# A change to a kernel

A Trainium2 kernel in Tile for eight cores. Each change is traced through the code before it is run; then its result is given, and at the end why.

## The inputs

From the reference program:

~~~python
kernel_name = 'mk_cond_seq_d1_seqx_r4_a1ac83'
~~~

The reference program's inputs, by name, type and shape, before any split over the cores:

~~~text
x: bfloat16 [8, 512, 256]
cond_1024: bfloat16 [8, 256]
L0_cond_ln1_w: bfloat16 [256]
L0_cond_ln1_b: bfloat16 [256]
L0_cond_ln2_w: bfloat16 [256]
L0_cond_ln2_b: bfloat16 [256]
L0_cond_wq: bfloat16 [256, 256]
L0_cond_bq: bfloat16 [256]
L0_cond_wk: bfloat16 [256, 256]
L0_cond_bk: bfloat16 [256]
L0_cond_wv: bfloat16 [256, 256]
L0_cond_bv: bfloat16 [256]
L0_cond_wo: bfloat16 [256, 256]
L0_cond_bo: bfloat16 [256]
L0_cond_wt_attn: bfloat16 [256, 512]
L0_cond_bt_attn: bfloat16 [512]
L0_cond_wt_ffn: bfloat16 [256, 512]
L0_cond_bt_ffn: bfloat16 [512]
L0_cond_w1: bfloat16 [256, 1024]
L0_cond_b1: bfloat16 [1024]
L0_cond_w2: bfloat16 [1024, 256]
L0_cond_b2: bfloat16 [256]
~~~

## The kernel

This version passes the check below.

~~~python
import numpy as np
from contextlib import ExitStack
from concourse import bass, mybir, masks
from concourse.libnrt import PhysicalAddress, logical_to_physical_core_id
from concourse.kernels.custom_comms.operand import get_peer_info
DT = mybir.dt
BF = DT.bfloat16
F32 = DT.float32
AF = mybir.ActivationFunctionType
OP = mybir.AluOpType
AX = mybir.AxisListType
ET = mybir.EngineType
P = "L0_cond_"
EPS = 1e-5
def input_shard_spec():
    return {
        "x": (("core_a", "core_b", "hbm"), None, None),
        "cond_1024": (("core_a", "core_b", "hbm"), None),
    }
def chip_cores(arm):
    base = arm.logical - arm.logical % 8
    return arm.logical % 8, [
        PhysicalAddress.from_phys(logical_to_physical_core_id(base + r, arm.node_id_4), node_id=arm.node_id_4)
        for r in range(8)
    ]
def kernel(tc, ins, outs):
    nc = tc.nc
    out = outs[0]
    W = {k[len(P):]: v for k, v in ins.items() if k.startswith(P)}
    with ExitStack() as es:
        const = es.enter_context(tc.sbuf_pool(name="const", bufs=1))
        work = es.enter_context(tc.sbuf_pool(name="work", bufs=2))
        ppool = es.enter_context(tc.sbuf_pool(name="ppool", bufs=14))
        pS = es.enter_context(tc.psum_pool(name="pS", bufs=2))
        pE = es.enter_context(tc.psum_pool(name="pE", bufs=3))
        pO = es.enter_context(tc.psum_pool(name="pO", bufs=1))
        every = const.tile([128, 8, 4, 256], BF, name="every")
        def row(ap, n):
            return ap[:].rearrange("(a b) -> a b", b=n)
        def wide(nm, c, d):
            t = const.tile([128, c, d], BF, name="w_" + nm)
            return t, W[nm][:, :].rearrange("(c p) d -> p c d", p=128)
        x = const.tile([128, 4, 256], BF, name="x")
        crows = const.tile([2, 128], BF, name="crows")
        rows = const.tile([8, 128], BF, name="rows")
        rows2 = const.tile([18, 128], BF, name="rows2")
        qkrows = const.tile([8, 128], BF, name="qkrows")
        b1rows = const.tile([8, 128], BF, name="b1rows")
        brow = const.tile([1, 256], BF, name="brow")
        b2b = const.tile([128, 256], BF, name="b2b")
        rowoff = {}
        for base, lst in ((2, (("ln1_w", 2), ("ln1_b", 2), ("bt_attn", 4))),
                          (10, (("ln2_w", 2), ("ln2_b", 2), ("bt_ffn", 4), ("b1", 8), ("bv", 2)))):
            for nm, k in lst:
                rowoff[nm] = (base, k)
                base += k
        def load_row(eng, nm):
            o, k = rowoff[nm]
            t, o = (rows, o - 2) if o < 10 else (rows2, o - 10)
            eng.dma_start(out=t[o:o + k, :], in_=row(W[nm], 128))
        def load_qk(eng, i, nm):
            eng.dma_start(
                out=qkrows[4 * i:4 * i + 4, :].rearrange("g (j e) -> g j e", e=32)[:, :, 1:17],
                in_=W[nm][:].rearrange("(g j e) -> g j e", g=4, e=16))
        wta, wta_d = wide("wt_attn", 2, 512)
        w_q, wq_d = wide("wq", 2, 256)
        w_k, wk_d = wide("wk", 2, 256)
        wv, wv_d = wide("wv", 2, 256)
        wo, wo_d = wide("wo", 2, 256)
        wtf, wtf_d = wide("wt_ffn", 2, 512)
        w1, w1_d = wide("w1", 2, 1024)
        w2, w2_d = wide("w2", 8, 256)
        dummy = const.tile([128, 512], BF, name="dummy")
        nc.vector.memset(dummy[:], 0.0)
        nc.vector.memset(qkrows[:], 0.0)
        epsc = const.tile([128, 1], F32, name="epsc")
        nc.vector.memset(epsc[:], EPS)
        xsrc = ins["x"][0, :, :].rearrange("(p t) d -> p t d", t=4)
        nc.sync.dma_start(out=x[:, 0:2, :], in_=xsrc[:, 0:2, :])
        nc.scalar.dma_start(out=x[:, 2:4, :], in_=xsrc[:, 2:4, :])
        nc.gpsimd.dma_start(out=w_k[:], in_=wk_d)
        nc.sync.dma_start(out=crows[:], in_=ins["cond_1024"][0, :].rearrange("(a b) -> a b", b=128))
        nc.scalar.dma_start(out=wta[:], in_=wta_d)
        load_row(nc.sync, "bt_attn")
        load_row(nc.sync, "ln1_w")
        load_row(nc.sync, "ln1_b")
        nc.gpsimd.dma_start(out=w_q[:], in_=wq_d)
        nc.scalar.preload_act_table_set("natural_log_exp_and_others")
        ident = const.tile([128, 128], BF, name="ident")
        masks.make_identity(nc, ident[:])
        load_qk(nc.gpsimd, 1, "bk")
        load_qk(nc.gpsimd, 0, "bq")
        kadd = const.tile([128, 4], F32, name="kadd")
        nc.gpsimd.memset(kadd[:], 0.0)
        for j in range(4):
            nc.gpsimd.memset(kadd[32 * j:32 * j + 1, :], 1.0)
        wqp = const.tile([128, 2, 16, 32], BF, name="wqp")
        wkp = const.tile([128, 2, 16, 32], BF, name="wkp")
        nc.vector.memset(wkp[:], 0.0)
        nc.vector.memset(wqp[:], 0.0)
        ones = const.tile([1, 128], BF, name="ones")
        nc.vector.memset(ones[:], 1.0)
        for c in range(2):
            nc.gpsimd.tensor_copy(wkp[:, c, :, 1:17], w_k[:, c, :].rearrange("p (h e) -> p h e", e=16))
        for c in range(2):
            nc.gpsimd.tensor_copy(wqp[:, c, :, 1:17], w_q[:, c, :].rearrange("p (h e) -> p h e", e=16))
        nms = []
        for i in range(4):
            t = const.tile([128, 4, 32], BF, name=f"nm{i}")
            nc.gpsimd.memset(t[:], 0.0)
            nms.append(t)
        vaug = const.tile([128, 4, 16, 17], BF, name="vaug")
        nc.gpsimd.memset(vaug[:, :, :, 16:17], 1.0)
        cc = es.enter_context(tc.collective(replica_groups=[list(range(8))], shared_outs=[every[:]], sems=4))
        nc.sync.dma_start(out=wv[:], in_=wv_d)
        for nm in ("bt_ffn", "ln2_w", "ln2_b", "bv", "b1"):
            load_row(nc.sync, nm)
        nc.sync.dma_start(out=wtf[:], in_=wtf_d)
        nc.sync.dma_start(out=wo[:], in_=wo_d)
        nc.sync.dma_start(out=brow[:], in_=row(W["bo"], 256))
        nc.sync.dma_start(out=w1[:], in_=w1_d)
        nc.sync.dma_start(out=w2[:], in_=w2_d)
        nc.sync.dma_start(out=b1rows[:], in_=row(W["b1"], 128))
        nc.sync.dma_start(out=b2b[:], in_=W["b2"][:].partition_broadcast(128))
        vec = const.tile([128, 28], F32, name="vec")
        vecb = const.tile([128, 28], BF, name="vecb")
        qkb = const.tile([128, 8], F32, name="qkb")
        def col(nm):
            o, k = rowoff[nm]
            return vec[:, o:o + k]
        def modvec_pe(wt, nm, ps=None):
            if ps is None:
                ps = pE.tile([128, 4], F32, name="ps_t" + nm, tag="E")
            for j in range(4):
                for c in range(2):
                    nc.tensor.matmul(ps[:, j:j + 1], wt[:, c, j * 128:(j + 1) * 128], vecb[:, c:c + 1], start=(c == 0), stop=(c == 1))
            return ps
        def modvec_dve(ps, btname, wname, bname, nm):
            u = const.tile([128, 4], F32, name="u" + nm)
            nc.vector.tensor_add(u[:], ps[:, 0:4], col(btname))
            A = const.tile([128, 2], F32, name="A" + nm)
            B = const.tile([128, 2], F32, name="B" + nm)
            nc.vector.scalar_tensor_tensor(A[:], u[:, 2:4], 1.0, col(wname), op0=OP.add, op1=OP.mult)
            nc.vector.scalar_tensor_tensor(B[:], u[:, 2:4], 1.0, col(bname), op0=OP.add, op1=OP.mult)
            nc.vector.tensor_add(B[:], B[:], u[:, 0:2])
            return A, B
        es.enter_context(tc.manual_schedule(engines={ET.PE, ET.Activation, ET.DVE}))
        OM = pO.tile([128, 512], F32, name="OM")
        def warm_e(n):
            for _ in range(n):
                ps = pE.tile([128, 512], F32, name="E", tag="E")
                nc.tensor.matmul(ps[:], dummy[:, 0:128], dummy[:], start=True, stop=True)
        def warm(n):
            for _ in range(n):
                S = pS.tile([128, 2, 512], F32, name="S", tag="S")
                nc.tensor.matmul(S[:, 0, :], dummy[:, 0:128], dummy[:], start=True, stop=True)
        z = const.tile([128, 4, 256], BF, name="z")
        st = const.tile([128, 4, 6], F32, name="st1")
        mv = const.tile([128, 4, 2], F32, name="mv1")
        rs = const.tile([128, 4], F32, name="rs1")
        warm(7)
        ps_c = pE.tile([128, 2], BF, name="ps_c", tag="E")
        nc.tensor.transpose(ps_c[:], crows[:, :], ident[0:2, 0:2])
        nc.scalar.copy(vecb[:, 0:2], ps_c[:])
        ps1 = modvec_pe(wta, "1")
        warm(2)
        ps_r = pE.tile([128, 8], BF, name="ps_r", tag="E")
        nc.tensor.transpose(ps_r[:], rows[:, :], ident[0:8, 0:8])
        warm(2)
        for t in range(4):
            nc.vector.bn_stats(st[:, t, :], x[:, t, :])
        for t in range(4):
            nc.vector.bn_aggr(mv[:, t, :], st[:, t, :])
        nc.scalar.activation(rs[:], mv[:, :, 1], AF.Ln, bias=epsc[:, 0:1])
        nc.scalar.activation(rs[:], rs[:], AF.Exp, scale=-0.5)
        nc.vector.tensor_copy(vec[:, 2:10], ps_r[:])
        A1, B1 = modvec_dve(ps1, "bt_attn", "ln1_w", "ln1_b", "1")
        for t in range(4):
            nc.vector.tensor_scalar(z[:, t, :], x[:, t, :], mv[:, t, 0:1], rs[:, t:t + 1], op0=OP.subtract, op1=OP.mult)
        ps_q = pE.tile([128, 512], BF, name="ps_q", tag="E")
        nc.tensor.transpose(ps_q[:, 0:8], qkrows[:, :], ident[0:8, 0:8])
        nc.scalar.copy(qkb[:, 0:4], ps_q[:, 0:4])
        xnT = const.tile([128, 2, 512], BF, name="xnT")
        zT = [pE.tile([128, 512], BF, name=f"zT{c}", tag="E") for c in range(2)]
        for t in range(4):
            for c in range(2):
                nc.tensor.transpose(zT[c][:, t * 128:(t + 1) * 128], z[:, t, c * 128:(c + 1) * 128], ident[:])
        nc.vector.tensor_scalar(xnT[:, 0, :], zT[0][:], A1[:, 0:1], B1[:, 0:1], op0=OP.mult, op1=OP.add)
        nc.scalar.activation(xnT[:, 1, :], zT[1][:], AF.Identity, bias=B1[:, 1:2], scale=A1[:, 1:2])
        nc.vector.tensor_add(qkb[:, 4:8], ps_q[:, 4:8], kadd[:])
        warm(3)
        qT = [const.tile([128, 512], BF, name=f"qT{i}") for i in range(4)]
        kT = [const.tile([128, 512], BF, name=f"kT{i}") for i in range(4)]
        def proj(which, hg, eng, t0=0, t1=4):
            wp, lst, off = (wqp, qT, 0) if which == "q" else (wkp, kT, 4)
            ts_ = slice(t0 * 128, t1 * 128)
            ps = pE.tile([128, 512], F32, name="ps_qk", tag="E")
            for c in range(2):
                nc.tensor.matmul(ps[:, ts_], wp[:, c, 4 * hg:4 * hg + 4, :].rearrange("p h e -> p (h e)"), xnT[:, c, ts_], start=(c == 0), stop=(c == 1))
            bias = qkb[:, off + hg:off + hg + 1]
            if eng == "v":
                nc.vector.tensor_scalar_add(lst[hg][:, ts_], ps[:, ts_], bias)
            else:
                nc.scalar.activation(lst[hg][:, ts_], ps[:, ts_], AF.Identity, bias=bias)
        def vproj(half):
            ps = pE.tile([128, 2, 256], F32, name="ps_v", tag="E")
            for i in range(2):
                kt = 2 * half + i
                for c in range(2):
                    nc.tensor.matmul(ps[:, i, :], xnT[:, c, kt * 128:(kt + 1) * 128], wv[:, c, :], start=(c == 0), stop=(c == 1))
            nc.scalar.copy(vaug[:, 2 * half:2 * half + 2, :, 0:16], ps[:].rearrange("p k (h e) -> p k h e", e=16))
        proj("k", 0, "a")
        proj("q", 0, "v", 0, 1)
        proj("k", 1, "a")
        proj("q", 1, "v", 0, 1)
        xb = const.tile([128, 4, 256], F32, name="xb")
        L = {}
        def late1():
            ps = OM[:, 0:9].bitcast(BF)
            nc.tensor.transpose(ps, rows2[:, :], ident[0:18, 0:18])
            nc.scalar.copy(vecb[:, 10:28], ps)
            nc.scalar.copy(vec[:, 10:28], ps)
        def late2():
            modvec_pe(wtf, "2", OM[:, 0:4])
        def late3():
            L["AB2"] = modvec_dve(OM[:, 0:4], "bt_ffn", "ln2_w", "ln2_b", "2")
            L["A2s"] = const.tile([128, 2], F32, name="A2s")
            nc.gpsimd.tensor_scalar_mul(L["A2s"][:], L["AB2"][0][:], 1.0 / 16)
        def late4():
            ps = OM[:, 0:256]
            o = rowoff["bv"][0]
            for c in range(2):
                nc.tensor.matmul(ps, vecb[:, o + c:o + c + 1].to_broadcast([128, 128]), wo[:, c, :], start=(c == 0), stop=False)
            nc.tensor.matmul(ps, ones[:, :], brow[:, :], start=False, stop=True)
            bob = const.tile([128, 256], F32, name="bob")
            nc.scalar.copy(bob[:], ps)
            for t in range(4):
                nc.gpsimd.tensor_add(xb[:, t, :], bob[:], x[:, t, :])
        x1 = const.tile([128, 4, 256], F32, name="x1")
        x1b = const.tile([128, 4, 256], F32, name="x1b")
        x2T = const.tile([128, 2, 512], BF, name="x2T")
        hT = const.tile([128, 8, 512], BF, name="hT")
        y = const.tile([128, 4, 256], BF, name="y")
        O = OM[:, 0:272].rearrange("p (h e) -> p h e", e=17)
        mT = OM[:, 272:400]
        Pb, Q2 = {}, {}
        flip = {}
        def pair(p):
            u = p // 2
            return u // 4, u % 4, 2 * ((p % 2) ^ flip[u])
        def s_pe(p):
            qt, hg, j0 = pair(p)
            S = pS.tile([128, 2, 512], F32, name="S", tag="S")
            for i in range(2):
                r = slice(32 * (j0 + i), 32 * (j0 + i) + 17)
                nc.tensor.matmul(S[:, i, :], qT[hg][r, qt * 128:(qt + 1) * 128], kT[hg][r, :], start=True, stop=True)
            return S
        def s_max(p, S):
            qt, hg, j0 = pair(p)
            nc.vector.tensor_reduce(nms[hg][:, j0:j0 + 2, 0], S[:], axis=AX.X, op=OP.max, negate=True)
        def shift(u):
            qt, hg = u // 4, u % 4
            nc.tensor.matmul(mT, nms[hg][:].rearrange("p j e -> p (j e)"), ident[:], start=True, stop=False)
            nc.tensor.matmul(mT, ident[:], qT[hg][:, qt * 128:(qt + 1) * 128], start=False, stop=True)
            q2 = work.tile([128, 128], BF, name="q2", bufs=4)
            nc.scalar.copy(q2[:], mT)
            Q2[u] = q2
        Et = {}
        def scoresT_pe(p, wide=False):
            qt, hg, j0 = pair(p)
            if wide:
                ps = pS.tile([128, 2, 4, 128], F32, name="Ew", tag="S")
                Et[p] = ps, [ps[:, i] for i in range(2)]
            else:
                Et[p] = None, [pE.tile([128, 4, 128], F32, name="E", tag="E")[:] for i in range(2)]
            for kt in range(4):
                for i in range(2):
                    r = slice(32 * (j0 + i), 32 * (j0 + i) + 17)
                    nc.tensor.matmul(Et[p][1][i][:, kt, :], kT[hg][r, kt * 128:(kt + 1) * 128], Q2[p // 2][r, :], start=True, stop=True)
        def scoresT_act(p):
            j0 = pair(p)[2]
            both, each = Et[p]
            if both is not None:
                Pt = work.tile([128, 2, 4, 128], BF, name="Pw")
                nc.scalar.activation(Pt[:], both[:], AF.Exp, scale=0.25)
                Pb[(p // 2, j0)], Pb[(p // 2, j0 + 1)] = Pt[:, 0], Pt[:, 1]
                return
            for i in range(2):
                Pt = ppool.tile([128, 4, 128], BF, name="Pt")
                nc.scalar.activation(Pt[:], each[i], AF.Exp, scale=0.25)
                Pb[(p // 2, j0 + i)] = Pt[:]
        def scoresT(p):
            scoresT_pe(p)
            scoresT_act(p)
        def av(u, js=range(4)):
            hg = u % 4
            for j in js:
                Pt = Pb[(u, j)]
                h = 4 * hg + j
                for kt in range(4):
                    nc.tensor.matmul(O[:, h, :], Pt[:, kt, :], vaug[:, kt, h, :], start=(kt == 0), stop=(kt == 3))
        on = const.tile([128, 4, 16, 16], BF, name="on")
        oT = const.tile([128, 4, 2, 128], BF, name="oT")
        z2 = const.tile([128, 4, 256], BF, name="z2")
        st2 = const.tile([128, 4, 6], F32, name="st2")
        mv2 = const.tile([128, 4, 2], F32, name="mv2")
        rs2 = const.tile([128, 4], F32, name="rs2")
        hsel = const.tile([8, 8, 128], BF, name="hsel")
        nc.gpsimd.tensor_copy(hsel[:], ident[0:8, 0:8].unsqueeze(2).to_broadcast([8, 8, 128]))
        def norm(t, h0=0, h1=16):
            rec = work.tile([128, h1 - h0], F32, name=f"rec{h1 - h0}")
            nc.vector.reciprocal(rec[:], O[:, h0:h1, 16])
            nc.vector.tensor_mul(on[:, t, h0:h1], O[:, h0:h1, 0:16], rec[:].unsqueeze(2).to_broadcast([128, h1 - h0, 16]))
        def oT_pe(ps, t0, t1):
            for t in range(t0, t1):
                o = on[:, t].rearrange("p h e -> p (h e)")
                for c in range(2):
                    nc.tensor.transpose(ps[:, t - t0, c, :], o[:, c * 128:(c + 1) * 128], ident[:])
        def oT_out(ps, t0, t1):
            nc.vector.tensor_copy(oT[:, t0:t1], ps)
        def wo_pe(ps, t0, t1):
            for t in range(t0, t1):
                for c in range(2):
                    nc.tensor.matmul(ps[:, t - t0, :], oT[:, t, c, :], wo[:, c, :], start=(c == 0), stop=(c == 1))
        def wo_out(ps, t0, t1):
            nc.vector.tensor_add(x1[:, t0:t1, :], ps, xb[:, t0:t1, :])
            for t in range(t0, t1):
                nc.vector.bn_stats(st2[:, t, :], x1[:, t, :])
            for t in range(t0, t1):
                nc.vector.bn_aggr(mv2[:, t, :], st2[:, t, :])
            nc.gpsimd.tensor_add(x1b[:, t0:t1, :], x1[:, t0:t1, :], b2b[:].unsqueeze(1).to_broadcast([128, t1 - t0, 256]))
        def rstd_act(t0, t1):
            nc.scalar.activation(rs2[:, t0:t1], mv2[:, t0:t1, 1], AF.Ln, bias=epsc[:, 0:1])
            nc.scalar.activation(rs2[:, t0:t1], rs2[:, t0:t1], AF.Exp, scale=-0.5)
        def rstd_dve(t):
            I32 = DT.int32
            v = work.tile([128, 1], F32, name="nv")
            g = work.tile([128, 1], F32, name="ng")
            w = work.tile([128, 1], F32, name="nw")
            nc.vector.tensor_scalar_add(v[:], mv2[:, t, 1:2], EPS)
            nc.vector.tensor_scalar(g[:].bitcast(I32), v[:].bitcast(I32), -0.5, float(0x5F3759DF), op0=OP.mult, op1=OP.add)
            for c, o in ((-3.0, g[:]), (-12.0, rs2[:, t:t + 1])):
                nc.vector.scalar_tensor_tensor(w[:], g[:], v[:, 0:1], g[:], op0=OP.mult, op1=OP.mult)
                nc.vector.scalar_tensor_tensor(o, w[:], c, g[:], op0=OP.add, op1=OP.mult)
        def z2_out(t0, t1):
            for t in range(t0, t1):
                nc.vector.tensor_scalar(z2[:, t, :], x1[:, t, :], mv2[:, t, 0:1], rs2[:, t:t + 1], op0=OP.subtract, op1=OP.mult)
        def z2T_pe(ps, t0, t1):
            for c in range(2):
                for t in range(t0, t1):
                    nc.tensor.transpose(ps[:, c, t - t0, :], z2[:, t, c * 128:(c + 1) * 128], ident[:])
        def z2T_out(ps, t0, t1, scaled=False):
            A2, B2 = L["AB2"]
            A2 = L["A2s"] if scaled else A2
            for c in range(2):
                nc.vector.tensor_scalar(x2T[:, c, t0 * 128:t1 * 128], ps[:, c].rearrange("p t q -> p (t q)"),
                                        A2[:, c:c + 1], B2[:, c:c + 1], op0=OP.mult, op1=OP.add)
        def w1_pe(ps, f, t0, t1, start=True, stop=True):
            for c in range(2):
                nc.tensor.matmul(ps, w1[:, c, f * 128:(f + 1) * 128], x2T[:, c, t0 * 128:t1 * 128], start=start and c == 0, stop=stop and c == 1)
        def gelu3(ps, f):
            o = rowoff["b1"][0] + f
            nc.scalar.activation(hT[:, f, 0:384], ps, AF.Gelu, bias=vec[:, o:o + 1])
        def w2_pe(ps, f, t, start, stop):
            nc.tensor.matmul(ps, hT[:, f, t * 128:(t + 1) * 128], w2[:, f, :], start=start, stop=stop)
        outv = out[:, :, :].rearrange("r (p t) d -> p r t d", t=4)
        def ship(i, t0, t1):
            for arm in tc.SwitchCoreId([ET.Pool, ET.SP], n=128):
                rank, pas = chip_cores(arm)
                masks_ = [None] + [get_peer_info(pas[r], pas[0]).peer_dma_mask for r in range(1, 8)]
                far = [r > 0 and bin(masks_[r]).count("1") < 16 for r in range(8)]
                if rank == 0:
                    if i == 0:
                        cc.wait_entry_barrier(synchronizes=[])
                    nc.sync.dma_start(out=outv[:, 0, t0:t1, :], in_=y[:, t0:t1, :])
                    for k in range(2):
                        rs_ = [r for r in range(1, 8) if far[r] == bool(k)]
                        inc = sum(bin(masks_[r]).count("1") for r in rs_)
                        if not rs_:
                            continue
                        runs = [[rs_[0], rs_[0] + 1]]
                        for r in rs_[1:]:
                            if r == runs[-1][1]:
                                runs[-1][1] += 1
                            else:
                                runs.append([r, r + 1])
                        cc.wait_inc(cc.sems[2 * i + k], inc, acquire=[every[:, a:b, t0:t1, :] for a, b in runs])
                        for a, b in runs:
                            nc.sync.dma_start(out=outv[:, a:b, t0:t1, :], in_=every[:, a:b, t0:t1, :])
                else:
                    p = get_peer_info(arm.pa, pas[0])
                    cc.remote_dma(every[:, rank, t0:t1, :], y[:, t0:t1, :], remote_sem=cc.sems[2 * i + far[rank]],
                                  pid=p.peer_pid, routing_id=p.peer_routing_id, dma_engine_mask=p.peer_dma_mask)
        plan = {}
        def at(t, fn, *a):
            plan.setdefault(t, []).append((fn, a))
        NP = 32
        LAG = 4
        at(0, proj, "k", 2, "a")
        at(0, proj, "q", 2, "a", 0, 1)
        at(1, proj, "k", 3, "a")
        at(1, proj, "q", 3, "a", 0, 1)
        at(2, vproj, 0)
        at(2, proj, "q", 0, "a", 1, 4)
        at(3, vproj, 1)
        at(3, proj, "q", 1, "a", 1, 4)
        at(1, late1)
        at(3, late2)
        at(4, late3)
        at(4, proj, "q", 2, "a", 1, 4)
        at(5, late4)
        at(6, proj, "q", 3, "a", 1, 4)
        for u in range(15):
            at(2 * u + LAG + 2, av, u)
        R = {}
        def sslot(shape, dt, nm):
            return pS.tile(shape, dt, name=nm, tag="S")
        def a1():
            R["oT"] = pE.tile([128, 3, 2, 128], BF, name="oT_ps", tag="E")
            oT_pe(R["oT"], 0, 3)
            oT_out(R["oT"][:], 0, 3)
        for t in range(NP):
            if t % 2 == 1 and t >= 3:
                shift(t // 2 - 1)
            if t % 8 == 5 and t > 8:
                norm(t // 8 - 1)
            if t % 2 == 0:
                flip[t // 2] = 1 - pair(t - LAG)[2] // 2 if t >= LAG else 0
            S = s_pe(t)
            if t >= LAG:
                scoresT(t - LAG)
            s_max(t, S)
            for fn, a in plan.pop(t, []):
                fn(*a)
        scoresT_pe(28)
        scoresT_pe(29, True)
        scoresT_act(28)
        a1()
        shift(15)
        scoresT_act(29)
        scoresT_pe(30)
        av(13)
        scoresT_act(30)
        scoresT_pe(31, True)
        R["wo"] = sslot([128, 3, 256], F32, "wo_ps")
        wo_pe(R["wo"], 0, 3)
        wo_out(R["wo"][:], 0, 3)
        av(14)
        norm(3, 0, 12)
        scoresT_act(31)
        rstd_act(0, 3)
        j0 = pair(30)[2]
        av(15, (j0, j0 + 1))
        av(15, (2 - j0, 3 - j0))
        norm(3, 12, 16)
        warm_e(2)
        ps = pE.tile([128, 1, 2, 128], BF, name="oT_ps3", tag="E")
        oT_pe(ps, 3, 4)
        oT_out(ps[:], 3, 4)
        z2_out(0, 3)
        OW = OM[:, 0:256].rearrange("p (t d) -> p t d", t=1)
        wo_pe(OW, 3, 4)
        wo_out(OW, 3, 4)
        R["z2"] = sslot([128, 2, 3, 128], BF, "z2_ps")
        z2T_pe(R["z2"], 0, 3)
        z2T_out(R["z2"], 0, 3)
        hp = {}
        def h_s():
            f = len(hp)
            ps = sslot([128, 2, 512], F32, "h_ps2")
            hp[f], hp[f + 1] = ps[:, 0, 0:384], ps[:, 1, 0:384]
        def h_e():
            hp[len(hp)] = pE.tile([128, 512], F32, name="h_ps", tag="E")[:, 0:384]
        def w1g(f):
            w1_pe(hp[f], f, 0, 3)
            gelu3(hp[f], f)
        h_s()
        w1g(0)
        w1g(1)
        h_s()
        w1g(2)
        w1g(3)
        rstd_dve(3)
        z2_out(3, 4)
        h_e()
        w1g(4)
        OZ = OM[:, 0:128].bitcast(BF).rearrange("p (c t q) -> p c t q", c=2, t=1)
        h_e()
        w1g(5)
        z2T_pe(OZ, 3, 4)
        z2T_out(OZ, 3, 4, True)
        h_e()
        w1g(6)
        h_e()
        w1g(7)
        yp = sslot([128, 3, 256], F32, "y_ps")
        for f in range(4):
            for t in range(3):
                w2_pe(yp[:, t, :], f, t, f == 0 and t != 1, False)
        hq = []
        for g in range(2):
            ps = pE.tile([128, 4, 128], F32, name="h_ps", tag="E")
            nc.tensor.matmul(ps[:], b1rows[:, :], hsel[:, 4 * g:4 * g + 4, :], start=True, stop=False)
            for f in range(4):
                w1_pe(ps[:, f, :], 4 * g + f, 3, 4, start=False, stop=(f == 3))
            nc.scalar.activation(hT[:, 4 * g:4 * g + 4, 384:512], ps[:], AF.Gelu)
        for f in range(4, 8):
            for t in range(3):
                w2_pe(yp[:, t, :], f, t, False, f == 7 and t != 0)
        nc.vector.tensor_add(y[:, 0:3, :], yp[:], x1b[:, 0:3, :])
        ship(0, 0, 3)
        yq = OM[:, 0:256]
        for f in range(8):
            w2_pe(yq, f, 3, f == 0, f == 7)
        nc.vector.tensor_add(y[:, 3, :], yq, x1b[:, 3, :])
        ship(1, 3, 4)
~~~

## The check

Each version is built for the chip and then run in the instruction-level simulator with its race detector on. The run must end, and the outputs must be finite and agree with the reference within bounds. A version can fail by a data race, a semaphore race, a deadlock, NaN or inf, wrong values, a read of memory that it has not written, or a refusal by the build. The simulator fills memory that was never written with NaN and refuses most reads of bytes that still belong to an earlier tile. Tile gives a tile its slot at its first write; tiles of one tag take their slots in the order in which the code first writes them, while other ready work may be reordered; a deadlock over slots is found when the kernel is built.

## Change 1, to the kernel above

~~~diff
--- before.py
+++ after.py
@@ -34,6 +34,7 @@
         pS = es.enter_context(tc.psum_pool(name="pS", bufs=2))
         pE = es.enter_context(tc.psum_pool(name="pE", bufs=3))
         pO = es.enter_context(tc.psum_pool(name="pO", bufs=1))
+        es.enter_context(tc.manual_schedule())
         every = const.tile([128, 8, 4, 256], BF, name="every")
         def row(ap, n):
             return ap[:].rearrange("(a b) -> a b", b=n)
@@ -78,6 +79,8 @@
         xsrc = ins["x"][0, :, :].rearrange("(p t) d -> p t d", t=4)
         nc.sync.dma_start(out=x[:, 0:2, :], in_=xsrc[:, 0:2, :])
         nc.scalar.dma_start(out=x[:, 2:4, :], in_=xsrc[:, 2:4, :])
+        ident = const.tile([128, 128], BF, name="ident")
+        masks.make_identity(nc, ident[:])
         nc.gpsimd.dma_start(out=w_k[:], in_=wk_d)
         nc.sync.dma_start(out=crows[:], in_=ins["cond_1024"][0, :].rearrange("(a b) -> a b", b=128))
         nc.scalar.dma_start(out=wta[:], in_=wta_d)
@@ -86,8 +89,6 @@
         load_row(nc.sync, "ln1_b")
         nc.gpsimd.dma_start(out=w_q[:], in_=wq_d)
         nc.scalar.preload_act_table_set("natural_log_exp_and_others")
-        ident = const.tile([128, 128], BF, name="ident")
-        masks.make_identity(nc, ident[:])
         load_qk(nc.gpsimd, 1, "bk")
         load_qk(nc.gpsimd, 0, "bq")
         kadd = const.tile([128, 4], F32, name="kadd")
@@ -135,21 +136,21 @@
                 for c in range(2):
                     nc.tensor.matmul(ps[:, j:j + 1], wt[:, c, j * 128:(j + 1) * 128], vecb[:, c:c + 1], start=(c == 0), stop=(c == 1))
             return ps
-        def modvec_dve(ps, btname, wname, bname, nm):
+        def modvec_dve(ps, btname, wname, bname, nm, between=lambda: None):
             u = const.tile([128, 4], F32, name="u" + nm)
             nc.vector.tensor_add(u[:], ps[:, 0:4], col(btname))
+            between()
             A = const.tile([128, 2], F32, name="A" + nm)
             B = const.tile([128, 2], F32, name="B" + nm)
             nc.vector.scalar_tensor_tensor(A[:], u[:, 2:4], 1.0, col(wname), op0=OP.add, op1=OP.mult)
             nc.vector.scalar_tensor_tensor(B[:], u[:, 2:4], 1.0, col(bname), op0=OP.add, op1=OP.mult)
             nc.vector.tensor_add(B[:], B[:], u[:, 0:2])
             return A, B
-        es.enter_context(tc.manual_schedule(engines={ET.PE, ET.Activation, ET.DVE}))
         OM = pO.tile([128, 512], F32, name="OM")
-        def warm_e(n):
+        def warm_s(n):
+            ps = pS.tile([128, 2, 512], F32, name="S", tag="S")
             for _ in range(n):
-                ps = pE.tile([128, 512], F32, name="E", tag="E")
-                nc.tensor.matmul(ps[:], dummy[:, 0:128], dummy[:], start=True, stop=True)
+                nc.tensor.matmul(ps[:, 0, :], dummy[:, 0:128], dummy[:], start=True, stop=True)
         def warm(n):
             for _ in range(n):
                 S = pS.tile([128, 2, 512], F32, name="S", tag="S")
@@ -158,28 +159,30 @@
         st = const.tile([128, 4, 6], F32, name="st1")
         mv = const.tile([128, 4, 2], F32, name="mv1")
         rs = const.tile([128, 4], F32, name="rs1")
+        for t in range(4):
+            nc.vector.bn_stats(st[:, t, :], x[:, t, :])
+        for t in range(4):
+            nc.vector.bn_aggr(mv[:, t, :], st[:, t, :])
         warm(7)
         ps_c = pE.tile([128, 2], BF, name="ps_c", tag="E")
         nc.tensor.transpose(ps_c[:], crows[:, :], ident[0:2, 0:2])
         nc.scalar.copy(vecb[:, 0:2], ps_c[:])
+        nc.scalar.activation(rs[:], mv[:, :, 1], AF.Ln, bias=epsc[:, 0:1])
+        nc.scalar.activation(rs[:], rs[:], AF.Exp, scale=-0.5)
         ps1 = modvec_pe(wta, "1")
         warm(2)
         ps_r = pE.tile([128, 8], BF, name="ps_r", tag="E")
         nc.tensor.transpose(ps_r[:], rows[:, :], ident[0:8, 0:8])
-        warm(2)
-        for t in range(4):
-            nc.vector.bn_stats(st[:, t, :], x[:, t, :])
-        for t in range(4):
-            nc.vector.bn_aggr(mv[:, t, :], st[:, t, :])
-        nc.scalar.activation(rs[:], mv[:, :, 1], AF.Ln, bias=epsc[:, 0:1])
-        nc.scalar.activation(rs[:], rs[:], AF.Exp, scale=-0.5)
+        def zt(t):
+            nc.vector.tensor_scalar(z[:, t, :], x[:, t, :], mv[:, t, 0:1], rs[:, t:t + 1], op0=OP.subtract, op1=OP.mult)
+        zt(0)
+        zt(1)
         nc.vector.tensor_copy(vec[:, 2:10], ps_r[:])
-        A1, B1 = modvec_dve(ps1, "bt_attn", "ln1_w", "ln1_b", "1")
-        for t in range(4):
-            nc.vector.tensor_scalar(z[:, t, :], x[:, t, :], mv[:, t, 0:1], rs[:, t:t + 1], op0=OP.subtract, op1=OP.mult)
-        ps_q = pE.tile([128, 512], BF, name="ps_q", tag="E")
-        nc.tensor.transpose(ps_q[:, 0:8], qkrows[:, :], ident[0:8, 0:8])
-        nc.scalar.copy(qkb[:, 0:4], ps_q[:, 0:4])
+        zt(2)
+        A1, B1 = modvec_dve(ps1, "bt_attn", "ln1_w", "ln1_b", "1", lambda: zt(3))
+        ps_q = pS.tile([128, 8], BF, name="ps_q", tag="S")
+        nc.tensor.transpose(ps_q[:], qkrows[:, :], ident[0:8, 0:8])
+        nc.scalar.copy(qkb[:], ps_q[:])
         xnT = const.tile([128, 2, 512], BF, name="xnT")
         zT = [pE.tile([128, 512], BF, name=f"zT{c}", tag="E") for c in range(2)]
         for t in range(4):
@@ -187,7 +190,7 @@
                 nc.tensor.transpose(zT[c][:, t * 128:(t + 1) * 128], z[:, t, c * 128:(c + 1) * 128], ident[:])
         nc.vector.tensor_scalar(xnT[:, 0, :], zT[0][:], A1[:, 0:1], B1[:, 0:1], op0=OP.mult, op1=OP.add)
         nc.scalar.activation(xnT[:, 1, :], zT[1][:], AF.Identity, bias=B1[:, 1:2], scale=A1[:, 1:2])
-        nc.vector.tensor_add(qkb[:, 4:8], ps_q[:, 4:8], kadd[:])
+        nc.gpsimd.tensor_add(qkb[:, 4:8], qkb[:, 4:8], kadd[:])
         warm(3)
         qT = [const.tile([128, 512], BF, name=f"qT{i}") for i in range(4)]
         kT = [const.tile([128, 512], BF, name=f"kT{i}") for i in range(4)]
@@ -198,10 +201,11 @@
             for c in range(2):
                 nc.tensor.matmul(ps[:, ts_], wp[:, c, 4 * hg:4 * hg + 4, :].rearrange("p h e -> p (h e)"), xnT[:, c, ts_], start=(c == 0), stop=(c == 1))
             bias = qkb[:, off + hg:off + hg + 1]
-            if eng == "v":
-                nc.vector.tensor_scalar_add(lst[hg][:, ts_], ps[:, ts_], bias)
-            else:
-                nc.scalar.activation(lst[hg][:, ts_], ps[:, ts_], AF.Identity, bias=bias)
+            half = (t0 * 128 + 256) if eng == "b" else (t1 if eng == "a" else t0) * 128
+            if half > t0 * 128:
+                nc.scalar.activation(lst[hg][:, t0 * 128:half], ps[:, t0 * 128:half], AF.Identity, bias=bias)
+            if half < t1 * 128:
+                nc.vector.tensor_scalar_add(lst[hg][:, half:t1 * 128], ps[:, half:t1 * 128], bias)
         def vproj(half):
             ps = pE.tile([128, 2, 256], F32, name="ps_v", tag="E")
             for i in range(2):
@@ -209,10 +213,10 @@
                 for c in range(2):
                     nc.tensor.matmul(ps[:, i, :], xnT[:, c, kt * 128:(kt + 1) * 128], wv[:, c, :], start=(c == 0), stop=(c == 1))
             nc.scalar.copy(vaug[:, 2 * half:2 * half + 2, :, 0:16], ps[:].rearrange("p k (h e) -> p k h e", e=16))
-        proj("k", 0, "a")
         proj("q", 0, "v", 0, 1)
+        proj("k", 0, "b")
+        proj("q", 1, "v", 0, 1)
         proj("k", 1, "a")
-        proj("q", 1, "v", 0, 1)
         xb = const.tile([128, 4, 256], F32, name="xb")
         L = {}
         def late1():
@@ -316,8 +320,11 @@
                 o = on[:, t].rearrange("p h e -> p (h e)")
                 for c in range(2):
                     nc.tensor.transpose(ps[:, t - t0, c, :], o[:, c * 128:(c + 1) * 128], ident[:])
-        def oT_out(ps, t0, t1):
-            nc.vector.tensor_copy(oT[:, t0:t1], ps)
+        def oT_out(ps, t0, t1, act=False):
+            if act:
+                nc.scalar.copy(oT[:, t0:t1], ps)
+            else:
+                nc.vector.tensor_copy(oT[:, t0:t1], ps)
         def wo_pe(ps, t0, t1):
             for t in range(t0, t1):
                 for c in range(2):
@@ -410,20 +417,32 @@
         at(4, proj, "q", 2, "a", 1, 4)
         at(5, late4)
         at(6, proj, "q", 3, "a", 1, 4)
-        for u in range(15):
-            at(2 * u + LAG + 2, av, u)
         R = {}
         def sslot(shape, dt, nm):
             return pS.tile(shape, dt, name=nm, tag="S")
-        def a1():
-            R["oT"] = pE.tile([128, 3, 2, 128], BF, name="oT_ps", tag="E")
-            oT_pe(R["oT"], 0, 3)
-            oT_out(R["oT"][:], 0, 3)
+        def eslot(shape, dt, nm):
+            return pE.tile(shape, dt, name=nm, tag="E")
+        def p1(t):
+            ps = eslot([128, 1, 2, 128], BF, "oT_ps")
+            oT_pe(ps, t, t + 1)
+            oT_out(ps[:], t, t + 1, True)
+        def p2(t):
+            R[t] = eslot([128, 1, 256], F32, "wo_ps")
+            wo_pe(R[t], t, t + 1)
+        def p3(t):
+            wo_out(R[t][:], t, t + 1)
+        for u in range(13):
+            at(2 * u + 1 + LAG + 2, av, u)
+        for t in range(3):
+            at(8 * t + 13, norm, t)
+            at(8 * t + 15, p1, t)
+        for t in range(2):
+            at(8 * t + 16, p2, t)
+            at(8 * t + 17, p3, t)
+            at(8 * t + 19, rstd_act, t, t + 1)
         for t in range(NP):
             if t % 2 == 1 and t >= 3:
                 shift(t // 2 - 1)
-            if t % 8 == 5 and t > 8:
-                norm(t // 8 - 1)
             if t % 2 == 0:
                 flip[t // 2] = 1 - pair(t - LAG)[2] // 2 if t >= LAG else 0
             S = s_pe(t)
@@ -432,85 +451,86 @@
             s_max(t, S)
             for fn, a in plan.pop(t, []):
                 fn(*a)
+        assert not plan
         scoresT_pe(28)
         scoresT_pe(29, True)
         scoresT_act(28)
-        a1()
+        p2(2)
         shift(15)
         scoresT_act(29)
-        scoresT_pe(30)
+        z2_out(0, 2)
+        p3(2)
         av(13)
+        scoresT_pe(30, True)
         scoresT_act(30)
-        scoresT_pe(31, True)
-        R["wo"] = sslot([128, 3, 256], F32, "wo_ps")
-        wo_pe(R["wo"], 0, 3)
-        wo_out(R["wo"][:], 0, 3)
+        R["z2"] = eslot([128, 2, 3, 128], BF, "z2_ps")
+        z2T_pe(R["z2"], 0, 2)
+        scoresT_pe(31)
+        rstd_act(2, 3)
+        scoresT_act(31)
+        z2_out(2, 3)
+        z2T_pe(R["z2"], 2, 3)
+        z2T_out(R["z2"], 0, 3)
         av(14)
         norm(3, 0, 12)
-        scoresT_act(31)
-        rstd_act(0, 3)
         j0 = pair(30)[2]
         av(15, (j0, j0 + 1))
+        warm_s(2)
         av(15, (2 - j0, 3 - j0))
         norm(3, 12, 16)
-        warm_e(2)
-        ps = pE.tile([128, 1, 2, 128], BF, name="oT_ps3", tag="E")
-        oT_pe(ps, 3, 4)
-        oT_out(ps[:], 3, 4)
-        z2_out(0, 3)
+        OB = OM[:, 0:128].bitcast(BF).rearrange("p (t c q) -> p t c q", t=1, c=2)
         OW = OM[:, 0:256].rearrange("p (t d) -> p t d", t=1)
-        wo_pe(OW, 3, 4)
-        wo_out(OW, 3, 4)
-        R["z2"] = sslot([128, 2, 3, 128], BF, "z2_ps")
-        z2T_pe(R["z2"], 0, 3)
-        z2T_out(R["z2"], 0, 3)
+        OZ = OM[:, 0:128].bitcast(BF).rearrange("p (c t q) -> p c t q", c=2, t=1)
         hp = {}
         def h_s():
             f = len(hp)
             ps = sslot([128, 2, 512], F32, "h_ps2")
             hp[f], hp[f + 1] = ps[:, 0, 0:384], ps[:, 1, 0:384]
         def h_e():
-            hp[len(hp)] = pE.tile([128, 512], F32, name="h_ps", tag="E")[:, 0:384]
+            hp[len(hp)] = eslot([128, 512], F32, "h_ps")[:, 0:384]
         def w1g(f):
             w1_pe(hp[f], f, 0, 3)
             gelu3(hp[f], f)
         h_s()
         w1g(0)
+        oT_pe(OB, 3, 4)
+        oT_out(OB, 3, 4)
         w1g(1)
-        h_s()
-        w1g(2)
-        w1g(3)
+        wo_pe(OW, 3, 4)
+        wo_out(OW, 3, 4)
         rstd_dve(3)
         z2_out(3, 4)
         h_e()
+        w1g(2)
+        h_e()
+        w1g(3)
+        h_e()
         w1g(4)
-        OZ = OM[:, 0:128].bitcast(BF).rearrange("p (c t q) -> p c t q", c=2, t=1)
-        h_e()
+        h_s()
         w1g(5)
+        w1g(6)
         z2T_pe(OZ, 3, 4)
         z2T_out(OZ, 3, 4, True)
         h_e()
-        w1g(6)
-        h_e()
         w1g(7)
-        yp = sslot([128, 3, 256], F32, "y_ps")
-        for f in range(4):
-            for t in range(3):
-                w2_pe(yp[:, t, :], f, t, f == 0 and t != 1, False)
-        hq = []
+        yp = sslot([128, 2, 256], F32, "y_ps")
+        for f in range(5):
+            for t in range(2):
+                w2_pe(yp[:, t, :], f, t, f == 0 and t == 0, False)
         for g in range(2):
-            ps = pE.tile([128, 4, 128], F32, name="h_ps", tag="E")
+            ps = eslot([128, 4, 128], F32, "h_ps")
             nc.tensor.matmul(ps[:], b1rows[:, :], hsel[:, 4 * g:4 * g + 4, :], start=True, stop=False)
             for f in range(4):
                 w1_pe(ps[:, f, :], 4 * g + f, 3, 4, start=False, stop=(f == 3))
             nc.scalar.activation(hT[:, 4 * g:4 * g + 4, 384:512], ps[:], AF.Gelu)
-        for f in range(4, 8):
-            for t in range(3):
-                w2_pe(yp[:, t, :], f, t, False, f == 7 and t != 0)
-        nc.vector.tensor_add(y[:, 0:3, :], yp[:], x1b[:, 0:3, :])
-        ship(0, 0, 3)
-        yq = OM[:, 0:256]
-        for f in range(8):
-            w2_pe(yq, f, 3, f == 0, f == 7)
-        nc.vector.tensor_add(y[:, 3, :], yq, x1b[:, 3, :])
-        ship(1, 3, 4)
+        for f in range(5, 8):
+            for t in range(2):
+                w2_pe(yp[:, t, :], f, t, False, f == 7 and t == 1)
+        nc.vector.tensor_add(y[:, 0:2, :], yp[:], x1b[:, 0:2, :])
+        ship(0, 0, 2)
+        for t in (2, 3):
+            ps = eslot([128, 256], F32, "y_ps")
+            for f in range(8):
+                w2_pe(ps[:], f, t, f == 0, f == 7)
+            nc.vector.tensor_add(y[:, t, :], ps[:], x1b[:, t, :])
+        ship(1, 2, 4)
~~~

### Trace

1. Hunks in order.
 - `manual_schedule()` is entered before all tiles, with no `engines=`, so the order also covers Pool and SP.
 - `ident` and `make_identity` move ahead of the `w_k` load on the Pool queue.
 - `modvec_dve` gains `between`; `warm_e` becomes `warm_s` (one S tile, n matmuls).
 - Head: `bn_stats`/`bn_aggr` and the two ACT `rs` steps move earlier; `zt(t)` is split; `ps_q` moves from tag E to tag S; the `qkb` bias add moves to Pool.
 - `proj` gains mode "b"; the order of the first four `proj` calls changes.
 - `oT_out` gains an ACT form.
 - Plan: av at 2u+7, norm at 8t+13, p1 at 8t+15, p2/p3 at 8t+16/17, `rstd_act` at 8t+19.
 - Tail: `z2_ps` becomes an E tile filled by two `z2T_pe` calls; new h tile order; OB joins OZ and OW on OM; `yp` becomes [128,2,256]; `ship` is split 0:2 and 2:4.

2. Does the Pool `qkb` add touch PSUM? The lines are `nc.scalar.copy(qkb[:], ps_q[:])` and then `nc.gpsimd.tensor_add(qkb[:, 4:8], qkb[:, 4:8], kadd[:])`. All three operands of the second are SBUF, so the Trainium skill's PSUM page, which bars GpSimd from PSUM, is respected. `ps_q` is [128,8] BF and its transpose has BF input.

3. Does the head starve on E? The E tiles are `ps_c`, `ps1`, `ps_r`, `zT0`, `zT1`, on 3 slots. `zT0` needs `ps_c` freed by the ACT copy. `zT1` needs `ps_r` freed by the `vec` copy, which stands on DVE after zt(0) and zt(1). Those need `rs` (ACT, behind the `vecb` copy) and `ps_r` (PE, before the zT transposes). None of them waits on a zT tile, so there is no cycle.

4. `proj` halves. "a" with (1,4): half = 512, so ACT does 128:512. "v" with (0,1): half = 0, so DVE does 0:128. "b" with (0,4): half = 256, so ACT does 0:256 and DVE 256:512 of one bank. Do two engines on one bank collide? The accesses belong to one tile, and Tile serializes same-bank accesses of two engines within a tensor. Each column of `kT[0]` is written once.

5. Loop trips. At t=13 the list holds `av(3)` and then `norm(0)`, since av is registered first; heads 0..15 of qt 0 are complete after u=3. At t=15 `av(4)` overwrites O after `norm(0)`, and `p1(0)` reads `on`, not O. At t=21 `av(7)` precedes `norm(1)`; at t=29 `av(11)` precedes `norm(2)`. The last loop trip, t=31, runs `av(12)` and `p1(2)`. Every key is at most 31, which satisfies `assert not plan`.

6. E slots at t=16..18. `scoresT(12)` takes two and `p2(0)` one. At t=17 `scoresT(13)` takes the two that ACT frees. `p3(0)` on DVE, behind `s_max(17)`, frees the third before the tiles of t=18 need it. `s_max(17)` needs `s_pe(17)`, earlier on PE. That chain moves forward.

7. P tiles. At t=2u+7 the live Pt tiles come from pairs 2u..2u+3, which is 8 of 14. After the loop pairs 29 and 30 use the two `Pw` slots and 31 uses Pt. No overflow.

8. Tail slots. `scoresT_pe(28)` takes two E and `p2(2)` the third, once ACT has copied `oT_ps` of t=2. `z2_ps` takes an E slot of pair 28 after `scoresT_act(28)`. `scoresT_pe(31)` takes the other pair 28 slot and the `wo_ps` one, which `p3(2)` frees. So three are held and allocation proceeds.

9. Where does each part of `z2_ps` get written? The unchanged body is `nc.tensor.transpose(ps[:, c, t - t0, :], z2[:, t, c * 128:(c + 1) * 128], ident[:])`. The tile is [128,2,3,128] BF.
 - `z2T_pe(R["z2"], 0, 2)`: t0=0, so t=0 goes to index 0 and t=1 to index 1, for c=0 and c=1.
 - `z2T_pe(R["z2"], 2, 3)`: t0=2, t=2, so t - t0 = 0. The destination is `ps[:, c, 0, :]` again.

 Token tile 2 therefore overwrites token tile 0, and index 2 is written by no line. In BF columns, c=0 index 2 is 256:384 and c=1 index 2 is 640:768.

10. Does anything read index 2? `z2T_out(R["z2"], 0, 3)` reads `ps[:, c].rearrange("p t q -> p (t q)")`, all three indices, into `x2T[:, c, 0:384]`. In bytes per partition the read covers 0..1535; bytes 512..767 and 1280..1535 of this tile have no writer. Its E slot held full-bank score tiles before, such as `[128, 4, 128]` F32 of 2048 bytes, so those bytes still belong to an earlier tile. Could a further `z2T_pe` close it? The only other call, `z2T_pe(OZ, 3, 4)`, targets OM. The suspicion stands: the DVE read of c=0 takes bytes this tile never wrote.

11. Could the passing version have had this? It called `z2T_pe(R["z2"], 0, 3)`, where t - t0 runs 0, 1, 2. The split call alone breaks the index, as the helper takes its offset from its own t0.

12. Remaining tail. OB, OZ and OW reuse OM columns 0:128 and 0:256 after `norm(3, 12, 16)` reads O; the same tensor orders them. h tiles: `h_s` gives 0,1; three `h_e` give 2,3,4; `h_s` gives 5,6; `h_e` gives 7, each made before its `w1g`. `yp` is one 2048-byte bank: start only at f=0, t=0 clears the bits of both halves, and the t=1 half then overwrites on its first matmul. This matches the zero-region rule in the Trainium skill's PSUM page.

13. `ship(0, 0, 2)` uses sems 0 and 1, `ship(1, 2, 4)` sems 2 and 3, with acquire slices over the same t range; `y` is complete for each range. The collective's internals under the wider manual schedule are not printed, and nothing is concluded from them.

14. Weighing: steps 2 to 8 give no cycle or illegal operand. Step 9 is fixed by indices and occurs on every schedule: `z2T_out` reads index 2 of `z2_ps`, which nothing wrote. Token tile 0 being overwritten would also give wrong values, but the refused read comes at the first consumer, before any output exists. The forecast is a failure by a read of unwritten bytes that an earlier tile left behind.

Verdict before the run: it reads memory that it has not written, or goes out of bounds (chance of passing: 3 in 100).

### Result

The version read memory that it had not written, or went out of bounds.

~~~text
concourse.bass_interp.WorkerFailure: Worker process crashed during simulation: 1 (exit code 1), 2 (exit code 1), 3 (exit code 1), 4 (exit code 1), 5 (exit code 1), 6 (exit code 1), 7 (exit code 1), 8 (exit code 1)
Worker 1 raised RuntimeError: Attempt to read data for psum tensor z2_ps_1284 (id: 132) accessed memory that's potentially conflicting with
- E_1219 (line 279, id: 127)
(The other workers' errors are in this exception's `raised`, and on stderr.)
~~~

## Trying a fix

Step 9 found this fault. The message's `z2_ps_1284` (id 132) is that tile, and `E_1219` (line 279, id 127) is the earlier score tile whose bytes remain. `z2T_pe(R["z2"], 2, 3)` must receive the view starting at index 2; `z2T_pe` stays correct for `OZ`.

~~~diff
--- before.py
+++ after.py
@@ -470,5 +470,5 @@
         scoresT_act(31)
         z2_out(2, 3)
-        z2T_pe(R["z2"], 2, 3)
+        z2T_pe(R["z2"][:, :, 2:3, :], 2, 3)
         z2T_out(R["z2"], 0, 3)
         av(14)
~~~

The view makes index 0 of the helper the tile's index 2, so token tiles 0, 1 and 2 fill 1536 bytes before `z2T_out` reads them. No slot, tile or instruction is added, and the order stays. The run stopped before the last token tile and the two `ship` calls, so a fault there could still show; their E, S and OM reuse moves forward in the code and `yp` fits one bank. A pass is likely. Chance of passing: 89 in 100.

The patched version passed the check.

The patched version ends the run within the check's bounds, so the refused read is gone and no second fault shows in the simulator; it was not run on a chip. The patch cures the fault: it redirects one call's destination, adds no order and gives up no part of the change. No other printed call needs the same mend. The change's other hunks passed only together, so none is proven alone.

## Why change 1 failed

The rule that decides the case comes from the code's index arithmetic, `t - t0`, and from the check's rule against reading an earlier tile's bytes: a caller of `z2T_pe` has to pass a view whose index 0 belongs to token tile t0. The single call with t0 = 0 protected these lines before the change. A chip would be harmed too: by the code, `x2T` would take token tile 2 in place of tile 0 and leftover scores in place of tile 2 (not run).

The trace in hindsight. The forecast was right. Steps 9 and 10 decided it, and they hold.

The failure settles that the build completed, so the slot cycles doubted in steps 3, 6 and 8 do not exist in the failing version. The patched version settles the rest of the tail in step 12, and the exchange between cores that step 13 left open, for the simulator only.

To carry over. When one call that fills a tile is split into several, check whether the helper indexes the destination from its own start argument, and list which indices each call writes against those the consumer reads.
